# A change to a kernel

A Trainium2 kernel in raw Bass. Each change is traced through the code before it is run; then its result is given, and at the end why.

## The inputs

From the reference program:

~~~python
kernel_name = 'mk_seq_postln_d1_jaxref_r8_4d3ddc'
~~~

The reference program's inputs, by name, type and shape:

~~~text
L0_attn_x: float32 [16, 512, 128]
L0_attn_Wq: float32 [128, 128]
L0_attn_Wk: float32 [128, 128]
L0_attn_Wv: float32 [128, 128]
L0_attn_Wo: float32 [128, 128]
L0_attn_bo: float32 [128]
L0_ffn_gamma: float32 [128]
L0_ffn_beta: float32 [128]
L0_ffn_Wg: float32 [8, 128]
L0_ffn_W1: float32 [8, 128, 512]
L0_ffn_b1: float32 [8, 512]
L0_ffn_W2: float32 [8, 512, 128]
L0_ffn_b2: float32 [8, 128]
~~~

## The kernel

This version passes the check below. Parts that the changes do not touch are left out, as marked.

~~~python
from contextlib import ExitStack
import concourse.bass as bass
from concourse import mybir
F32 = mybir.dt.float32
F32R = mybir.dt.float32r
BF16 = mybir.dt.bfloat16
I32 = mybir.dt.int32
ALU = mybir.AluOpType
ACT = mybir.ActivationFunctionType
AX = mybir.AxisListType
P = 128
HD = 8
EPS = 1e-5
NEG = -1.0e30
SKIP = 1 << 24
ROW = 132
class At:
    def __init__(self, value, parity, loop):
        self.value, self.parity, self.loop = value, parity % 2, loop
    def plus(self, k):
        return At(self.value + k, self.parity + k, self.loop)
    def exists(self, n):
        return self.loop or 0 <= self.value < n
def wait_apart(eng, passed, sem, value):
    eng.wait_ge(sem, value)
    if not isinstance(value, int):
        eng.sem_inc(passed, 1)
def need(eng, sem, per, b, n, passed=None):
    if b.loop or b.value * per + n > 0:
        if passed is None:
            eng.wait_ge(sem, b.value * per + n)
        else:
            wait_apart(eng, passed, sem, b.value * per + n)
def build_program(nc, x, wq, wk, wv, wo, bo, gamma, beta, wg, w1, b1, w2, b2, out):
    NB, S, D = x.shape
    E, _, F = w1.shape
    NH = D // HD
    QB = S // P
    FC = F // P
    T = NB * S
    TOPK = 2
    REG = T + P
    NT = T * TOPK // P + E
    SCALE = float(HD) ** -0.5
    GH = 4
    UNITS = 3 * NH
    AUNITS = 3 * NH // 2
    ROUTE = 20
    RING = 8
    WEIGHTS = 6
    assert (S, D, NH, QB, FC, E) == (512, 128, 16, 4, 4, 8) and NB % 2 == 0 and NT % RING == 0
    x_rows = x.rearrange("b s d -> (b s) d")
    out_rows = out.rearrange("b s d -> (b s) d")
    rows_d = nc.dram_tensor("rows_d", (E * REG + E * P, ROW), F32, kind="Internal").ap()
    y_d = nc.dram_tensor("y_d", (T * TOPK, D), F32, kind="Internal").ap()
    qk_d = nc.dram_tensor("qk_d", (2, 2, 2, P, S), F32, kind="Internal").ap()
    att_d = nc.dram_tensor("att_d", (16, HD, NH, S // 16), F32, kind="Internal").ap()
    x2_d = nc.dram_tensor("x2_d", (T, D), F32, kind="Internal").ap()
    with ExitStack() as ctx:
        def sb(name, shape, dt=F32):
            return ctx.enter_context(nc.sbuf_tensor(name, shape, dt))
        def pb(name, shape):
            return ctx.enter_context(nc.psum_tensor(name, shape, F32))
        sems = {}
        def sem(name):
            if name not in sems:
                sems[name] = ctx.enter_context(nc.semaphore(name))
            return sems[name]
        kside = sb("kside", [P, 2, NH // GH, S], F32R)
        qside = sb("qside", [P, 2, NH // GH, S], F32R)
        probs = sb("probs", [P, 8, 1280])
        vpad = sb("vpad", [P, 2, QB, NH, 32])
        xin = sb("xin", [P, 2, QB, D])
        xbo = sb("xbo", [P, 2, QB, D])
        xt = sb("xt", [P, S])
        qhl = sb("qhl", [P, 2, S], F32R)
        khl = sb("khl", [P, 2, S], F32R)
        ucp = sb("ucp", [P, S])
        urec = sb("urec", [P, QB, 8])
        att = sb("att", [P, QB, D])
        attt = sb("attt", [P, S])
        rows16 = sb("rows16", [P, S])
        ysum = sb("ysum", [P, QB, D])
        x1 = sb("x1", [P, QB, D])
        x2 = sb("x2", [P, QB, D])
        xc = sb("xc", [P, QB, D])
        xn = sb("xn", [P, 2, QB, TOPK, ROW])
        xnt = sb("xnt", [P, S])
        negmax = sb("negmax", [P, 2, QB, GH])
        mhl = sb("mhl", [P, QB, GH, 2], F32R)
        mt = sb("mt", [2 * GH, S])
        wq_s, wk_s, wv_s, wo_s = (sb(n, [P, D]) for n in ("wq_s", "wk_s", "wv_s", "wo_s"))
        wgt = sb("wgt", [P, E])
        bo_b, gam_b, bet_b = (sb(n, [P, D]) for n in ("bo_b", "gam_b", "bet_b"))
        ident = sb("ident", [P, P])
        identb = sb("identb", [P, P], BF16)
        maskb = sb("maskb", [P, P], BF16)
        lowerb = sb("lowerb", [P, P], BF16)
        onesb = sb("onesb", [P, P], BF16)
        stats = sb("stats", [P, 2, QB, 6])
        mv = sb("mv", [P, 2, QB, 2])
        rs = sb("rs", [P, 2, 6, QB])
        halfneg = sb("halfneg", [P, QB])
        lg = sb("lg", [P, QB, E])
        rt = sb("rt", [P, 12, QB, E])
        rv = sb("rv", [P, 8, QB])
# ... lines 107 to 119 left out
        w2_s = probs[:, :, :].rearrange("p r n -> p (r n)")[:, E * F:2 * E * F].rearrange(
            "p (e c d) -> p e c d", e=E, c=FC)
        w1_t = sb("w1_t", [P, 2, F])
        b1_s = sb("b1_s", [P, E, FC])
        b1_r = sb("b1_r", [E * FC, P])
# ... lines 125 to 142 left out
        ps_s = pb("ps_s", [P, 2, 512])
        ps_a = pb("ps_a", [P, 4, 512])
        ps_v = pb("ps_v", [P, 512])
        ps_m = pb("ps_m", [P, 512])
        QSTART = [0, P, 2 * P, 3 * P]
        PCOL = {0: 0, 1: 512, 3: 896, 2: 1024}
        PER = {"xT": 1, "qT": 1, "kT": 1, "v": 1, "mT": 4, "uT": 2, "aT": 1, "wo": 1, "nT": 1}
        MISC = {0: ("xT", 1, 0), 1: ("mT", 0, 1), 2: ("kT", 1, 0), 3: ("qT", 1, 0), 4: ("v", 1, 0),
                5: ("mT", 0, 2), 6: ("uT", -1, 1), 7: ("aT", -1, 0), 9: ("mT", 0, 3), 10: ("nT", -2, 0),
                12: ("wo", -1, 0), 13: ("mT", 1, 0), 14: ("uT", 0, 0)}
        LG_STEP, RK_STEP = 12, 4
        in_spare = ps_a[:, 2, 3 * P:3 * P + (QB + 1) * E]
        IN_TURN = [MISC[h] for h in sorted(MISC)]
        PARTS, SPARE, MSTEP = 4, 3, 16
        HROWS = PARTS * HD
        PLACED = (16 * 4, 16 * 3)
        def ready(stage):
            return sem("ready_" + stage)
        def freed(stage):
            return sem("freed_" + stage)
        def iterations(eng, body, first=-1):
            for i in range(first, 3):
                body(At(i, i, False))
            with eng.Fori(3, NB - 4, 2) as r:
                body(At(r, 1, True))
                body(At(r + 1, 0, True))
            for i in range(NB - 3, NB + 3):
                body(At(i, i, False))
        def tiles(eng, body):
            for t in range(RING):
                body(0, t)
            with eng.Fori(RING, NT - 2 * RING + 1, RING) as j:
                for t in range(RING):
                    body(j, t)
            for t in range(RING):
                body(NT - RING, t)
        def wait_from(eng, s, j, n):
            if isinstance(j, int) and j + n <= 0:
                return
            eng.wait_ge(s, j + n)
        def across(t, *shape):
            return t.unsqueeze(1).broadcast_to([P, *shape, t.shape[-1]])
        def along(t, n):
            return t.unsqueeze(len(t.shape)).broadcast_to([*t.shape, n])
        def place_max(act, b, g):
            if not b.exists(NB):
                return
            need(act, freed("mT"), 4, b, g + 1, sem("act_passed"))
            act.dma_start(qside[SPARE:P:MSTEP, b.parity, g, :].bitcast(F32), mt[:, :]).then_inc(
                sem("max_placed"), 16)
        def store_side(sp, b, side, what, hl):
            name = "qk"[what]
            if hl == 0:
                need(sp, sem(name + "_high"), 1, b, 1, sem("sp_passed"))
                need(sp, sem(name + "_placed"), PLACED[what], b, -PLACED[what], sem("sp_passed"))
            else:
                need(sp, freed(name + "T"), 1, b, 1, sem("sp_passed"))
            sp.dma_start(qk_d[b.parity, what, hl], side[:, hl, :].bitcast(F32)).then_inc(
                sem(f"{name}_stored{hl}"), 16)
        def place_side(sp, b, what, hl):
            name = "qk"[what]
            need(sp, sem(f"{name}_stored{hl}"), 16, b, 16, sem("sp_passed"))
            for part in range(3):
                if ((0, 0, 1), (0, 1, 0))[what][part] != hl:
                    continue
                to = (qside, kside)[what]
                of = qk_d[b.parity, what, hl].rearrange("(g x) n -> x g n", x=GH * HD)
                sp.dma_start(to[part:P:PARTS, b.parity, :, :].bitcast(F32), of).then_inc(sem(name + "_placed"), 16)
        def body_sp(sp, i):
            nxt, prev, ahead = i.plus(1), i.plus(-1), i.plus(2)
            if ahead.exists(NB):
                need(sp, sem("xbo_ready"), 1, i, 1, sem("sp_passed"))
                need(sp, ready("xT"), 1, i, 1, sem("sp_passed"))
                sp.dma_start(xin[:, ahead.parity], x_rows[bass.ds(ahead.value * S, S), :].rearrange(
                    "(i p) d -> p i d", p=P)).then_inc(sem(f"x_in{ahead.parity}"), 16)
            if nxt.exists(NB):
                if not i.loop and i.value < 1:
                    sp.wait_ge(sem(f"kside_ones{nxt.parity}"), 16 * 2)
                    sp.wait_ge(sem("qside_zero"), nxt.parity + 1)
                need(sp, sem("scores_ready"), UNITS, i, 0, sem("sp_passed"))
                if i.exists(NB):
                    need(sp, sem("max_scores"), AUNITS, i, 1, sem("sp_passed"))
                sp.dma_start(qside[SPARE:P:MSTEP, nxt.parity, :, :].bitcast(F32),
                             kside[SPARE + PARTS:P:MSTEP, nxt.parity, :, :].bitcast(F32)).then_inc(sem("q_placed"), 16)
                store_side(sp, nxt, khl, 1, 0)
                store_side(sp, nxt, khl, 1, 1)
                place_side(sp, nxt, 1, 0)
                store_side(sp, nxt, qhl, 0, 0)
                store_side(sp, nxt, qhl, 0, 1)
                place_side(sp, nxt, 1, 1)
                place_side(sp, nxt, 0, 0)
                place_side(sp, nxt, 0, 1)
            if prev.plus(-1).exists(NB):
                b = prev.plus(-1)
                need(sp, sem("x2_ready"), 1, b, 1, sem("sp_passed"))
                sp.dma_start(x2_d[bass.ds(b.value * S, S), :].rearrange("(i p) d -> p i d", p=P),
                             x2[:, :, :]).then_inc(sem("x2_stored"), 16)
            if prev.exists(NB):
                need(sp, freed("aT"), 1, prev, 1, sem("sp_passed"))
                need(sp, sem("rows16_in"), 16, prev, 0, sem("sp_passed"))
                for d in range(HD):
                    sp.dma_start(att_d[:, d].rearrange("r h o -> h r o"),
                                 attt[d:P:HD, :].rearrange("h (r o) -> h r o", r=16)).then_inc(sem("att_stored"), 16)
                need(sp, sem("att_stored"), 16 * HD, prev, 16 * HD, sem("sp_passed"))
                need(sp, ready("wo"), 1, prev, 0, sem("sp_passed"))
                sp.dma_start(rows16[:, :], att_d.rearrange("r d h o -> (r d) (h o)")).then_inc(sem("rows16_in"), 16)
        block = ctx.enter_context(nc.Block())
        @block.sync
        def _(sp):
            sp.dma_start(xin[:, 0], x_rows[0:S, :].rearrange("(i p) d -> p i d", p=P)).then_inc(sem("x_in0"), 16)
            def load_heads(t, w, done):
                for k in range(2):
                    for p2 in range(2):
                        n = (8 * k + 4 * p2) * HD
                        of = w[:, 64 * k:64 * k + 64].rearrange("r (j p d) -> r p j d", j=GH, p=2)[:, p2]
                        sp.dma_start(t[:, n:n + GH * HD].rearrange("r (j d) -> r j d", j=GH), of).then_inc(
                            sem(done), 16)
            def place_ones(par):
                for half in range(2):
                    sp.dma_start(kside[SPARE:P:MSTEP, par, 2 * half:2 * half + 2, :].bitcast(F32),
                                 w1_t[0:2 * GH, :, :]).then_inc(sem(f"kside_ones{par}"), 16)
            load_heads(wk_s, wk, "head_weights")
            load_heads(wq_s, wq, "head_weights")
            load_heads(wv_s, wv, "head_weights")
            sp.wait_ge(sem("ones_ready"), 1)
            sp.wait_ge(sem("kside_zero0"), 1)
            place_ones(0)
            sp.dma_start(wo_s[:], wo).then_inc(sem("weights_in"), 16)
            body_sp(sp, At(-1, 1, False))
            for t, w in ((bo_b, bo), (gam_b, gamma), (bet_b, beta)):
                sp.dma_start(t[:], w.unsqueeze(0).broadcast_to([P, D])).then_inc(sem("weights_in"), 16)
            sp.dma_start(wgt[:, :], wg.rearrange("e d -> d e"),
                         allow_slow_non_contiguous=True).then_inc(sem("weights_in"), 16)
            sp.dma_start(b1_r[:, :], b1.rearrange("e (c p) -> (e c) p", p=P)).then_inc(sem("weights_in"), 16)
            sp.wait_ge(sem("kside_zero1"), 1)
# ... lines 278 to 282 left out
            def body(i):
                if not i.loop and i.value == NB + 1:
                    sp.wait_ge(sem("pv_done"), 4 * NB)
                    sp.dma_start(w1_s, w1.rearrange("e p f -> p e f")).then_inc(sem("experts_in"), 16)
                    sp.dma_start(b2_b, b2.unsqueeze(0).broadcast_to([P, E, D])).then_inc(sem("experts_in"), 16)
                    for e in range(E):
                        sp.dma_start(w2_s[:, e], w2[e].rearrange("(c p) d -> p c d", p=P)).then_inc(
                            sem("experts_in"), 16)
                body_sp(sp, i)
            iterations(sp, body, first=0)
            sp.wait_ge(sem("ends_ready"), 1)
            for e in range(E):
                row = sp.value_load(cnt_i[0:1, 2, e:e + 1], min_val=0, max_val=E * REG - P)
                sp.dma_start(rows_d[bass.ds(row, P), :], zrow[:, :]).then_inc(sem("pad_tiles"), 16)
            sp.wait_ge(sem("plan_ready"), 1)
            sp.wait_ge(sem("rows_sent"), 16 * TOPK * QB * NB)
            sp.wait_ge(sem("pad_tiles"), 16 * 2 * E)
            def load_tile(j, t):
                row = sp.value_load(plan_i[0:1, 0, bass.ds(j + t, 1)], min_val=0, max_val=(E * REG + E * P - P))
                sp.dma_start(xs[:, t, :], rows_d[bass.ds(row, P), :]).then_inc(sem(f"tile_in{t}"), 16)
            for t in range(RING):
                load_tile(0, t)
# ... lines 305 to 311 left out
            def load_last(b, r):
                sp.dma_start(y_t[:, r].rearrange("p (i n) -> p i n", i=QB),
                             y_d[bass.ds(b * (S * TOPK), S * TOPK), :].rearrange(
                                 "(i p k) d -> p i (k d)", p=P, k=TOPK)).then_inc(sem(f"y_in{r}"), 16)
                sp.dma_start(x2_t[:, r].rearrange("p (i n) -> p i n", i=QB),
                             x2_d[bass.ds(b * S, S), :].rearrange("(i p) d -> p i d", p=P)).then_inc(
                                 sem(f"y_in{r}"), 16)
            def store_last(b, r):
                wait_apart(sp, sem("sp_passed"), sem("o_ready"), b + 1)
                sp.dma_start(out_rows[bass.ds(b * S, S), :].rearrange("(i p) d -> p i d", p=P),
                             o_t[:, r]).then_inc(sem(f"stored{r}"), 16)
# ... lines 323 to 332 left out
                sp.wait_ge(sem(f"stored{r}"), 16 * (NB // 4))
        @block.gpsimd
        def _(pool):
            chain = [0]
            def link(ins):
                chain[0] += 1
                ins.then_inc(sem("pool_chain"), 1)
                pool.wait_ge(sem("pool_chain"), chain[0])
            pool.memset(ident[:], 0.0)
            pool.memset(identb[:], 0.0)
            pool.memset(onesb[:], 1.0)
            pool.memset(maskb[:], 0.0)
            pool.memset(halfneg[:], -0.5)
            link(pool.memset(lowerb[:], 0.0))
            for m in (ident, identb):
                pool.affine_select(out=m[:], in_=m[:], pattern=[[-1, P]], compare_op=ALU.not_equal, fill=1.0,
                                   base=0, channel_multiplier=1)
            pool.affine_select(out=maskb[:], in_=maskb[:], pattern=[[-1, P]], compare_op=ALU.is_ge, fill=NEG,
                               base=0, channel_multiplier=1)
            pool.affine_select(out=lowerb[:], in_=lowerb[:], pattern=[[-1, P]], compare_op=ALU.is_ge,
                               fill=1.0, base=0, channel_multiplier=1).then_inc(sem("consts"), 1)
            pool.memset(qside[:, 0].bitcast(F32), 0.0).then_inc(sem("qside_zero"), 1)
            pool.memset(vpad[:, 0], 0.0)
            link(pool.memset(vpad[:, 1], 0.0))
            vh = vpad[:, :, :, :, :].rearrange("p a b (k g j) c -> p (a b k) g j c", k=2, g=2)
            pool.memset(vh[:, :, 0, :, 8:16], 1.0)
            pool.memset(vh[:, :, 1, :, 24:32], 1.0).then_inc(sem("vpad_set"), 1)
            pool.iota(wtab_i[:], pattern=[[0, QB], [-1, E]], base=E, channel_multiplier=0)
            pool.iota(used_i[:], pattern=[[REG, E]], base=0, channel_multiplier=0)
            pool.iota(dest_i[:], pattern=[[TOPK * P, QB], [1, TOPK]], base=0, channel_multiplier=TOPK)
            pool.iota(tile_i[:], pattern=[[1, NT]], base=0, channel_multiplier=0)
            pool.memset(xn[:], 0.0)
            link(pool.memset(zrow[:], 0.0))
            pool.tensor_copy(wtab[:], wtab_i[:])
            pool.tensor_copy(used[:], used_i[:])
            pool.tensor_copy(first_row[:], used_i[:])
            pool.tensor_copy(tile_f[:], tile_i[:])
            pool.tensor_copy(dest[:], dest_i[:])
            link(pool.memset(zrow[:, D:D + 1].bitcast(I32), SKIP))
            pool.memset(onehot[:], 0.0).then_inc(sem("zrow_ready"), 1)
            pool.memset(qside[:, 1].bitcast(F32), 0.0).then_inc(sem("qside_zero"), 1)
            pool.memset(kside[:, 1].bitcast(F32), 0.0).then_inc(sem("kside_zero1"), 1)
            def body(i):
                nxt, prev, rb, late = i.plus(1), i.plus(-1), i.plus(-2), i.plus(-3)
                for h in range(NH):
                    if i.exists(NB):
                        need(pool, sem("exp_done"), UNITS, i, 3 * h + 2, sem("pool_passed"))
                        pr = probs[:, h % 8, :]
                        first = pr[:, 0:1024].rearrange("p (a n) -> p a n", a=2)[:, :, 0:P]
                        pool.affine_select(out=first, in_=first, pattern=[[0, 2], [1, P]],
                                           compare_op=ALU.is_ge, fill=0.0, base=0,
                                           channel_multiplier=-1).then_inc(sem("masked"), 1)
                        need(pool, sem("exp_done"), UNITS, i, 3 * h + 3, sem("pool_passed"))
                        last = pr[:, 896:1152].rearrange("p (a n) -> p a n", a=2)
                        pool.affine_select(out=last, in_=last, pattern=[[0, 2], [1, P]],
                                           compare_op=ALU.is_ge, fill=0.0, base=0,
                                           channel_multiplier=-1).then_inc(sem("masked"), 1)
                    if rb.exists(NB) and 7 <= h <= 9:
                        make_rows(pool, rb, h - 7)
# ... lines 392 to 417 left out
            def rstd(pool, b, which):
# ... lines 419 to 421 left out
                for k, step in enumerate((
# ... lines 423 to 431 left out
                    step().then_inc(sem(f"rstd{which}"), 1)
            def make_rows(pool, b, part):
                if part == 0:
                    need(pool, sem("xc_ready"), 1, b, 1, sem("pool_passed"))
                    pool.tensor_tensor(xc[:], xc[:], across(gam_b[:], QB), ALU.mult).then_inc(sem("xn_steps"), 1)
                if part == 1:
                    need(pool, ready("nT"), 1, b.plus(-1), 0, sem("pool_passed"))
# ... lines 439 to 448 left out
            def send(j, t):
                wait_apart(pool, sem("pool_passed"), sem("ys_ready"), j + (t + 1))
                pool.indirect_dma_start(
                    y_d, bass.IndirectOffsetOnAxis(ap=xs[:, t, D:D + 1].bitcast(I32), axis=0), ys[:, t, :], None,
                    bounds_check=T * TOPK - 1, oob_is_err=False).then_inc(sem(f"sent{t}"), 16)
            tiles(pool, send)
            def zrstd(b, r):
# ... lines 456 to 473 left out
        def _(act):
# ... lines 475 to 502 left out
            def copy_v(act, b):
                need(act, ready("v"), 1, b, 1)
                need(act, sem("pv_done"), 4, b.plus(-1), 0)
                if not b.loop and b.value == 0:
                    act.wait_ge(sem("vpad_set"), 1)
                of = ps_m[:].rearrange("p (a g j d) -> p a g j d", a=2 * QB, g=2, j=GH)
                to = vpad[:, b.parity].rearrange("p b (k g j) c -> p (b k) g j c", k=2, g=2)
                nc.scalar.activation(to[:, :, 0, :, 0:HD], of[:, :, 0], ACT.Copy)
                nc.scalar.activation(to[:, :, 1, :, 16:16 + HD], of[:, :, 1], ACT.Copy).then_inc(freed("v"), 1)
            def normalize(b, which, q, dst, src, done):
                if q == 0:
                    need(act, sem(f"rstd{which}"), 7, b, 7)
                ins = nc.scalar.activation(dst[:, q, :], src[:, q, :], ACT.Identity,
                                           bias=rs[:, which, 5, q:q + 1], scale=rs[:, which, 3, q:q + 1])
                if q == QB - 1:
                    ins.then_inc(sem(done), 1)
            def copy_u(act, b, k):
                need(act, sem("pv_done"), 4, b, 2 * k + 2)
                need(act, ready("uT"), 2, b, k)
                nc.scalar.activation(ucp[:], ps_v[:], ACT.Copy).then_inc(sem("u_copied"), 1)
# ... lines 523 to 561 left out
            def hidden(j, t):
                e = act.value_load(plan_i[0:1, 1, bass.ds(j + t, 1)], min_val=0, max_val=E - 1)
                act.wait_ge(sem("h_ready"), j + (t + 1))
                wait_from(act, sem("y_ready"), j, t - 3)
                for c in range(FC):
                    ins = nc.scalar.activation(ht[:, t % 4, c, :], ps_a[:, t % 4, c * P:(c + 1) * P],
                                               ACT.Gelu_apprx_tanh,
                                               bias=b1_s[:, bass.ds(e, 1), c:c + 1].rearrange("p a b -> p (a b)"))
                ins.then_inc(sem("ht_ready"), 1)
            tiles(act, hidden)
            def last_norm(b, r):
                act.wait_ge(sem("zrstd"), b * 7 + 7 * (r + 1))
                if not isinstance(b, int):
                    act.wait_ge(sem(f"stored{r}"), b * 4)
                for q in range(QB):
                    ins = nc.scalar.activation(o_t[:, r, q, :], z_t[:, r, q, :], ACT.Identity,
                                               bias=zrs[:, r, 5, q:q + 1], scale=zrs[:, r, 3, q:q + 1])
                ins.then_inc(sem("o_ready"), 1)
# ... lines 580 to 585 left out
        def _(pe):
            turn = {}
            def misc(i, name, off, place):
                b = i.plus(off)
                if not b.exists(NB):
                    return
                at = IN_TURN.index((name, off, place))
                for back in range(1, len(IN_TURN)):
                    n2, off2, place2 = IN_TURN[(at - back) % len(IN_TURN)]
                    b2_ = i.plus(off2 - (1 if at - back < 0 else 0))
                    if b2_.exists(NB):
                        need(pe, freed(n2), PER[n2], b2_, place2 + 1)
                        break
                stages[name](b, place).then_inc(ready(name), 1)
            def tr(src):
                for q in range(QB):
                    ins = pe.transpose(ps_m[:, q * P:(q + 1) * P], src(q), ident[:])
                return ins
            def st_xT(b, place):
                need(pe, sem(f"x_in{b.parity}"), 8, b, 16 - 8 * b.parity)
                return tr(lambda q: xin[:, b.parity, q, :])
            def st_kT(b, place):
                need(pe, freed("xT"), 1, b, 1)
                if not b.loop and b.value == 0:
                    pe.wait_ge(sem("head_weights"), 16 * 12)
                return pe.matmul(ps_m[:], wk_s[:], xt[:], start=True, stop=True)
            def st_qT(b, place):
                return pe.matmul(ps_m[:], wq_s[:], xt[:], start=True, stop=True)
            def st_v(b, place):
                for q in range(QB):
                    ins = pe.matmul(ps_m[:, q * P:(q + 1) * P], xt[:, q * P:(q + 1) * P], wv_s[:],
                                    start=True, stop=True)
                return ins
            def st_mT(b, g):
                need(pe, sem("max_split"), 8, b, 2 * g + 2)
                for q in range(QB):
                    ins = pe.transpose(ps_m[0:2 * GH, q * P:(q + 1) * P],
                                       mhl[:, q].bitcast(F32).rearrange("p a b -> p (a b)"), ident[:])
                return ins
            def st_uT(b, k):
                need(pe, sem("u_copied"), 2, b, k + 1)
                return tr(lambda q: ucp[:, q * P:(q + 1) * P])
            def st_aT(b, place):
                need(pe, freed("uT"), 2, b, 2)
                return tr(lambda q: att[:, q, :])
            def st_wo(b, place):
                need(pe, sem("rows16_in"), 16, b, 16)
                if not b.loop and b.value == 0:
                    pe.wait_ge(sem("weights_in"), 16 * WEIGHTS)
                for q in range(QB):
                    ins = pe.matmul(ps_m[:, q * P:(q + 1) * P], rows16[:, q * P:(q + 1) * P], wo_s[:],
                                    start=True, stop=True)
                return ins
            def st_nT(b, place):
                need(pe, sem("xn_steps"), 4, b, 4)
                return tr(lambda q: xn[:, b.parity, q, 0, 0:D])
            def spare(i, mb, h):
                b = i.plus(-2 if h == LG_STEP else -3)
                if h not in (LG_STEP, RK_STEP) or not b.exists(NB):
                    return
                if not mb.exists(NB):
                    pe.wait_ge(sem("max_taken"), AUNITS * NB)
                if h == LG_STEP:
                    need(pe, freed("nT"), 1, b, 1)
                    need(pe, sem("route"), ROUTE, b.plus(-1), 14)
                    for q in range(QB):
                        ins = pe.matmul(in_spare[:, q * E:(q + 1) * E], xnt[:, q * P:(q + 1) * P],
                                        wgt[:], start=True, stop=True)
                    ins.then_inc(ready("lg"), 1)
                    return
                need(pe, sem("route"), ROUTE, b, 12)
                pe.matmul(in_spare, lowerb[:], onehot[:].rearrange("p a e -> p (a e)"), start=True,
                          stop=False)
                for s in range(QB):
                    ins = pe.matmul(in_spare[:, (s + 1) * E:].rearrange("p (a e) -> p a e", e=E), onesb[:],
                                    across(onehot[:, s, :], QB - s), start=False, stop=(s == QB - 1))
                ins.then_inc(ready("rk"), 1)
            stages = dict(xT=st_xT, qT=st_qT, kT=st_kT, v=st_v, mT=st_mT, uT=st_uT, aT=st_aT, wo=st_wo,
                          nT=st_nT)
            def rows_of(h):
                return slice(HROWS * (h % GH), HROWS * (h % GH + 1))
            def scores(i, h, u):
                if not i.exists(NB):
                    return
                g, n = h // GH, 3 * h + u
                if h % GH == 0 and u == 0:
                    need(pe, sem("max_placed"), 16 * 4, i, 16 * (g + 1))
                need(pe, sem("exp_done"), UNITS, i, n - 1)
                for kb, q0, c0 in (((0, 0, 0),), ((1, P, P),), ((3, 2 * P, 0), (2, 2 * P, 2 * P)))[u]:
                    ins = pe.matmul(ps_s[:, n % 2, c0:c0 + S - q0],
                                    kside[rows_of(h), i.parity, g, kb * P:(kb + 1) * P],
                                    qside[rows_of(h), i.parity, g, q0:S], start=True, stop=True)
                ins.then_inc(sem("scores_ready"), 1)
            def maxima(b, n, i, h):
                if not b.exists(NB):
                    if n % 3 == 1:
                        spare(i, b, h)
                    return
                if n == 0:
                    need(pe, sem("q_placed"), PLACED[0], b, PLACED[0])
                    need(pe, sem("k_placed"), PLACED[1], b, PLACED[1])
                need(pe, sem("max_taken"), AUNITS, b, n - 1)
                if n % 3 == 1:
                    spare(i, b, h)
                blocks = (((3, S, 0),), ((2, 3 * P, 0),), ((0, 2 * P, 0), (1, 2 * P, 2 * P)))[n % 3]
                for s in range(2):
                    h = 2 * (n // 3) + s
                    to = ps_a[:, 2 * (n % 2) + s, :]
                    for qb, nk, c0 in blocks:
                        pe.matmul(to[:, c0:c0 + nk], qside[rows_of(h), b.parity, h // GH, qb * P:(qb + 1) * P],
                                  kside[rows_of(h), b.parity, h // GH, 0:nk], start=(c0 == 0), stop=False)
                for s in range(2):
                    to = ps_a[:, 2 * (n % 2) + s, :]
                    if n % 3 == 2:
                        ins = pe.matmul(to.rearrange("p (a n) -> p a n", n=P)[:, 0:QB:QB - 1, :], identb[:],
                                        across(maskb[:], 2), start=False, stop=True)
                    else:
                        c1 = (QB - 1 - n % 3) * P
                        ins = pe.matmul(to[:, c1:c1 + P], identb[:], maskb[:], start=False, stop=True)
                ins.then_inc(sem("max_scores"), 1)
            def values(b, g, kbs):
                if not b.exists(NB):
                    return
                if kbs[0] == 0:
                    need(pe, sem("masked"), 2 * NH, b, 2 * GH * (g + 1))
                    if g == 0:
                        need(pe, freed("v"), 1, b, 1)
                    if g % 2 == 0:
                        need(pe, sem("u_copied"), 2, b, g // 2)
                for kb in kbs:
                    for j in range(GH):
                        h = GH * g + j
                        c = PCOL[kb]
                        ins = pe.matmul(ps_v[32 * j:32 * j + 32, kb * P:S], vpad[:, b.parity, kb, h, :],
                                        probs[:, h % 8, c:c + S - kb * P],
                                        start=(g % 2 == 0 and kb == 0), stop=(g % 2 == 1 and kb == kbs[-1] == 2),
                                        skip_group_check=True)
                if kbs[-1] == 2:
                    ins.then_inc(sem("pv_done"), 1)
            pe.wait_ge(sem("consts"), 1)
            def body(i):
                for h in range(NH):
                    mb, mg = (i, h // 4 + 2) if h < 8 else (i.plus(1), h // 4 - 2)
                    mu = 6 * mg + 3 * (h % 4 // 2)
                    scores(i, h, 0)
                    maxima(mb, mu + (2 if h % 2 else 0), i, h)
                    scores(i, h, 1)
                    if h in MISC:
# ... lines 734 to 742 left out
            pe.wait_ge(sem("route"), ROUTE * NB)
            pe.transpose(ps_m[:, 0:E * FC], b1_r[:, :], ident[0:E * FC, 0:E * FC]).then_inc(sem("b1_turned"), 1)
            pe.wait_ge(sem("b1_ready"), 1)
            pe.wait_ge(sem("plan_ready"), 1)
            pe.wait_ge(sem("experts_in"), 16 * (E + 2))
            def turn_tile(j, t):
                pe.wait_ge(sem(f"tile_in{t % RING}"), j * (16 // RING) + 16 * (t // RING + 1))
                wait_from(pe, sem("xst_ready"), j, t - 1)
                to = (ps_m, ps_v)[t % 2]
                pe.transpose(to[:, 0:P], xs[:, t % RING, 0:D], ident[:]).then_inc(sem("tile_turned"), 1)
            def first_product(j, t):
                pe.wait_ge(sem("xst_ready"), j + (t + 1))
                pe.wait_ge(sem("w1_ready"), j + (t + 1))
                wait_from(pe, sem("ht_ready"), j, t - 3)
                for c in range(FC):
                    ins = pe.matmul(ps_a[:, t % 4, c * P:(c + 1) * P], w1_t[:, t % 2, c * P:(c + 1) * P],
                                    xst[:, t % 4, :], start=True, stop=True)
                ins.then_inc(sem("h_ready"), 1)
            def second_product(j, t):
                e = pe.value_load(plan_i[0:1, 1, bass.ds(j + t, 1)], min_val=0, max_val=E - 1)
                pe.wait_ge(sem("ht_ready"), j + (t + 1))
                wait_from(pe, sem("ys_ready"), j, t - 1)
                for c in range(FC):
                    ins = pe.matmul(ps_s[:, t % 2, 0:D], ht[:, t % 4, c, :],
                                    w2_s[:, bass.ds(e, 1), c, :].rearrange("p a d -> p (a d)"),
                                    start=(c == 0), stop=(c == FC - 1))
                ins.then_inc(sem("y_ready"), 1)
            def tile(j, t):
                last = isinstance(j, int) and j + t == NT - 1
                first_product(j, t)
                if not (isinstance(j, int) and j + t >= NT - 2):
                    turn_tile(j, t + 2)
                if not (isinstance(j, int) and j + t == 0):
                    second_product(j, t - 1)
                if last:
                    second_product(j, t)
            turn_tile(0, 0)
            turn_tile(0, 1)
            tiles(pe, tile)
        @block.vector
        def _(dve):
            dve.memset(w1_t[0:2 * GH, :, :], 1.0).then_inc(sem("ones_ready"), 1)
            dve.memset(kside[:, 0].bitcast(F32), 0.0).then_inc(sem("kside_zero0"), 1)
            def maximum(b, n, part):
                if not b.exists(NB):
                    return
                need(dve, sem("max_scores"), AUNITS, b, n + 1)
                qb, nk, c0 = (((3, S, 0),), ((2, 3 * P, 0),), ((1, 2 * P, 2 * P), (0, P, 0)))[n % 3][part]
                s = 2 * (n // 3 % 2)
                ins = nc.vector.tensor_reduce(
                    negmax[:, n // 6 % 2, qb, s:s + 2], ps_a[:, 2 * (n % 2):2 * (n % 2) + 2, c0:c0 + nk], AX.X, ALU.max,
                    negate=True)
                if n % 3 < 2 or part == 1:
                    ins.then_inc(sem("max_taken"), 1)
            def split_max(b, g, low):
                if not b.exists(NB):
                    return
                if not low:
                    need(dve, sem("max_taken"), AUNITS, b, 6 * (g + 1))
                    need(dve, ready("mT"), 4, b, g)
                    nc.vector.tensor_copy(mhl[:, :, :, 0], negmax[:, g % 2]).then_inc(sem("max_split"), 1)
                else:
                    need(dve, sem("max_split"), 8, b, 2 * g + 1)
                    nc.vector.tensor_tensor(mhl[:, :, :, 1], negmax[:, g % 2], mhl[:, :, :, 0].bitcast(F32),
                                            ALU.subtract).then_inc(sem("max_split"), 1)
            def copy_max(b, g):
                if not b.exists(NB):
                    return
                need(dve, ready("mT"), 4, b, g + 1)
                need(dve, sem("max_placed"), 64, b, 16 * g)
                nc.vector.tensor_copy(mt[:], ps_m[0:2 * GH, :]).then_inc(freed("mT"), 1)
            def low_part(b, side, name, high, stage):
                need(dve, sem(high), 1, b, 1)
                nc.vector.tensor_tensor(side[:, 1], ps_m[:], side[:, 0].bitcast(F32),
                                        ALU.subtract).then_inc(freed(stage), 1)
            def divide(b, k, second):
                of = ps_m[:].rearrange("p (q a c) -> p q a c", q=QB, c=16)
                if not second:
                    need(dve, ready("uT"), 2, b, k + 1)
                    nc.vector.reciprocal(urec[:], of[:, :, :, 8]).then_inc(sem("recip"), 1)
                else:
                    need(dve, sem("recip"), 2, b, k + 1)
                    need(dve, ready("aT"), 1, b, 0)
                    nc.vector.tensor_tensor(att[:, :, 64 * k:64 * k + 64].rearrange("p q (a d) -> p q a d", d=HD),
                                            of[:, :, :, 0:HD], along(urec[:], HD), ALU.mult).then_inc(freed("uT"), 1)
            def statistics(b, which, src):
                for q in range(QB):
                    ins = nc.vector.bn_stats(stats[:, which, q, :], src[:, q, :])
                ins.then_inc(sem("stats"), 1)
            def aggregate(b, which):
                need(dve, sem("stats"), 2, b, which + 1, sem("dve_passed"))
                for q in range(QB):
                    ins = nc.vector.bn_aggr(mv[:, which, q, :], stats[:, which, q, :])
                ins.then_inc(sem(f"var{which}"), 1)
            V = nc.vector
            best, d_best, z, e2, c1, v2, c2 = (rv[:, k] for k in (0, 3, 6, 4, 1, 2, 5))
            eq1, diff, ex, w1c, m1, rest, eq2, w2c, m2, place, p1, p2 = (rt[:, k] for k in range(12))
            def g(b, k):
                return gates[:, bass.ds(b.value * QB, QB), k]
            ROUTING = [
# ... lines 843 to 868 left out
            def route(b, n):
# ... lines 870 to 886 left out
                ROUTING[n](b)[-1].then_inc(sem("route"), 1)
            def rows_of(b):
                if not b.exists(NB):
                    return
                need(dve, sem("route"), ROUTE, b, 15)
                with nc.allow_low_precision(reason="row numbers, whole and under 2**24"):
                    V.tensor_reduce(slot[:, b.parity, 0], p1, AX.X, ALU.add)
                    V.tensor_reduce(slot[:, b.parity, 1], p2, AX.X, ALU.add).then_inc(sem("slot_ready"), 1)
# ... lines 895 to 960 left out
            step = [0]
            def link(ins):
                step[0] += 1
                ins.then_inc(sem("plan_steps"), 1)
                dve.wait_ge(sem("plan_steps"), step[0])
# ... lines 966 to 991 left out
            def weights(j, t):
                e = dve.value_load(plan_i[0:1, 1, bass.ds(j + t, 1)], min_val=0, max_val=E - 1)
                wait_from(dve, sem("h_ready"), j, t - 1)
                V.tensor_copy(w1_t[:, t % 2, :],
                              w1_s[:, bass.ds(e, 1), :].rearrange("p a f -> p (a f)")).then_inc(sem("w1_ready"), 1)
            def turned(j, t):
                dve.wait_ge(sem("tile_turned"), j + (t + 1))
                wait_from(dve, sem("h_ready"), j, t - 3)
                V.tensor_copy(xst[:, t % 4, :], (ps_m, ps_v)[t % 2][:, 0:P]).then_inc(sem("xst_ready"), 1)
            def result(j, t):
                e = dve.value_load(plan_i[0:1, 1, bass.ds(j + t, 1)], min_val=0, max_val=E - 1)
                dve.wait_ge(sem("y_ready"), j + (t + 1))
                before = j * (16 // RING) + 16 * (t // RING)
                if not (isinstance(j, int) and before <= 0):
                    dve.wait_ge(sem(f"sent{t % RING}"), before)
                V.tensor_tensor(ys[:, t % RING, :], ps_s[:, t % 2, 0:D],
                                b2_b[:, bass.ds(e, 1), :].rearrange("p a d -> p (a d)"),
                                ALU.add).then_inc(sem("ys_ready"), 1)
            def tile(j, t):
                at = j + t if isinstance(j, int) else None
                if at is None or at < NT - 1:
                    weights(j, t + 1)
                if at is None or at < NT - 2:
                    turned(j, t + 2)
                if at is None or at >= 1:
                    result(j, t - 1)
                if at == NT - 1:
                    result(j, t)
# ... lines 1020 to 1023 left out
            def add_choice(b, r, k):
# ... lines 1025 to 1032 left out
                for q in range(QB):
                    gate = gates[:, bass.ds(b * QB + (r * QB + q), 1), k]
                    ins = V.scalar_tensor_tensor(out=z_t[:, r, q, :], in0=yt[:, q, k, :], scalar=gate,
                                                 in1=z_t[:, r, q, :] if k else xt2[:, q, :],
                                                 op0=ALU.mult, op1=ALU.add)
                ins.then_inc(sem("z_done" if k else "z_half"), 1)
            def last_statistics(b, r):
                dve.wait_ge(sem("z_done"), b + (r + 1))
                for q in range(QB):
                    ins = V.bn_stats(zst[:, r % 4, q, :], z_t[:, r % 4, q, :])
                ins.then_inc(sem("zstats"), 1)
            def last_aggregate(b, r):
                wait_apart(dve, sem("dve_passed"), sem("zstats"), b + (r + 1))
                for q in range(QB):
                    ins = V.bn_aggr(zmv[:, r % 4, q, :], zst[:, r % 4, q, :])
                ins.then_inc(sem("zvar"), 1)
            def last_sum(b, r):
                first = isinstance(b, int) and b + r == 0
                add_choice(b, r, 0)
                if not first:
                    last_statistics(b, r - 1)
                add_choice(b, r, 1)
                if not first:
                    last_aggregate(b, r - 1)
# ... lines 1057 to 1063 left out
def kernel(**inputs):
# ... lines 1065 to 1071 left out
    args = [nc.dram_tensor(n, arrays[n].shape, mybir.dt.from_np(arrays[n].dtype), kind="ExternalInput").ap()
            for n in names]
    out = nc.dram_tensor("out", arrays[names[0]].shape, F32, kind="ExternalOutput").ap()
# ... lines 1075 to 1077 left out
~~~

## The check

Each version is built for the chip and then run in the instruction-level simulator with its race detector on. The run must end, and the outputs must be finite and agree with the reference within bounds. A version can fail by a data race, a semaphore race, a deadlock, NaN or inf, wrong values, a read of memory that it has not written, or a refusal by the build. The simulator fills memory that was never written with NaN and refuses most reads of bytes that still belong to an earlier tile.

## Change 1, to the kernel above

~~~diff
--- before.py
+++ after.py
@@ -66,7 +66,7 @@
             if name not in sems:
                 sems[name] = ctx.enter_context(nc.semaphore(name))
             return sems[name]
-        kside = sb("kside", [P, 2, NH // GH, S], F32R)
+        kside = sb("kside", [P, 2, 2, NH // GH, S], F32R)
         qside = sb("qside", [P, 2, NH // GH, S], F32R)
         probs = sb("probs", [P, 8, 1280])
         vpad = sb("vpad", [P, 2, QB, NH, 32])
@@ -87,14 +87,15 @@
         xn = sb("xn", [P, 2, QB, TOPK, ROW])
         xnt = sb("xnt", [P, S])
         negmax = sb("negmax", [P, 2, QB, GH])
-        mhl = sb("mhl", [P, QB, GH, 2], F32R)
+        mhl = sb("mhl", [P, QB, 2, 2, 2], F32R)
         mt = sb("mt", [2 * GH, S])
         wq_s, wk_s, wv_s, wo_s = (sb(n, [P, D]) for n in ("wq_s", "wk_s", "wv_s", "wo_s"))
         wgt = sb("wgt", [P, E])
         bo_b, gam_b, bet_b = (sb(n, [P, D]) for n in ("bo_b", "gam_b", "bet_b"))
         ident = sb("ident", [P, P])
-        identb = sb("identb", [P, P], BF16)
-        maskb = sb("maskb", [P, P], BF16)
+        diagb = sb("diagb", [P, 3 * P // 2], BF16)
+        pastb = sb("pastb", [P, 3 * P // 2], BF16)
+        pasth = sb("pasth", [P, 3 * P // 2], BF16)
         lowerb = sb("lowerb", [P, P], BF16)
         onesb = sb("onesb", [P, P], BF16)
         stats = sb("stats", [P, 2, QB, 6])
@@ -153,9 +154,9 @@
         LG_STEP, RK_STEP = 12, 4
         in_spare = ps_a[:, 2, 3 * P:3 * P + (QB + 1) * E]
         IN_TURN = [MISC[h] for h in sorted(MISC)]
-        PARTS, SPARE, MSTEP = 4, 3, 16
-        HROWS = PARTS * HD
-        PLACED = (16 * 4, 16 * 3)
+        HALF = P // 2
+        RSTEP, SPARE, MSTEP = 8, 6, 16
+        PLACED = (16 * 7, 16 * 6)
         def ready(stage):
             return sem("ready_" + stage)
         def freed(stage):
@@ -205,9 +206,11 @@
             for part in range(3):
                 if ((0, 0, 1), (0, 1, 0))[what][part] != hl:
                     continue
-                to = (qside, kside)[what]
-                of = qk_d[b.parity, what, hl].rearrange("(g x) n -> x g n", x=GH * HD)
-                sp.dma_start(to[part:P:PARTS, b.parity, :, :].bitcast(F32), of).then_inc(sem(name + "_placed"), 16)
+                of = qk_d[b.parity, what, hl].rearrange("(g e y) n -> e y g n", e=2, y=2 * HD)
+                for e in range(2):
+                    row = 2 * part + e
+                    to = kside[row:P:RSTEP, b.parity, e] if what else qside[row:P:RSTEP, b.parity]
+                    sp.dma_start(to.bitcast(F32), of[e]).then_inc(sem(name + "_placed"), 16)
         def body_sp(sp, i):
             nxt, prev, ahead = i.plus(1), i.plus(-1), i.plus(2)
             if ahead.exists(NB):
@@ -217,13 +220,13 @@
                     "(i p) d -> p i d", p=P)).then_inc(sem(f"x_in{ahead.parity}"), 16)
             if nxt.exists(NB):
                 if not i.loop and i.value < 1:
-                    sp.wait_ge(sem(f"kside_ones{nxt.parity}"), 16 * 2)
+                    sp.wait_ge(sem(f"kside_ones{nxt.parity}"), 16 * 8)
                     sp.wait_ge(sem("qside_zero"), nxt.parity + 1)
                 need(sp, sem("scores_ready"), UNITS, i, 0, sem("sp_passed"))
                 if i.exists(NB):
                     need(sp, sem("max_scores"), AUNITS, i, 1, sem("sp_passed"))
                 sp.dma_start(qside[SPARE:P:MSTEP, nxt.parity, :, :].bitcast(F32),
-                             kside[SPARE + PARTS:P:MSTEP, nxt.parity, :, :].bitcast(F32)).then_inc(sem("q_placed"), 16)
+                             kside[SPARE + 1:P:MSTEP, nxt.parity, 0].bitcast(F32)).then_inc(sem("q_placed"), 16)
                 store_side(sp, nxt, khl, 1, 0)
                 store_side(sp, nxt, khl, 1, 1)
                 place_side(sp, nxt, 1, 0)
@@ -258,9 +261,12 @@
                         sp.dma_start(t[:, n:n + GH * HD].rearrange("r (j d) -> r j d", j=GH), of).then_inc(
                             sem(done), 16)
             def place_ones(par):
-                for half in range(2):
-                    sp.dma_start(kside[SPARE:P:MSTEP, par, 2 * half:2 * half + 2, :].bitcast(F32),
-                                 w1_t[0:2 * GH, :, :]).then_inc(sem(f"kside_ones{par}"), 16)
+                for e in range(2):
+                    for half in range(2):
+                        row = SPARE + MSTEP * (4 * half + 2 * e)
+                        for g in range(0, NH // GH, 2):
+                            sp.dma_start(kside[row:row + MSTEP + 1:MSTEP, par, e, g:g + 2].bitcast(F32),
+                                         w1_t[0:2, :, :]).then_inc(sem(f"kside_ones{par}"), 16)
             load_heads(wk_s, wk, "head_weights")
             load_heads(wq_s, wq, "head_weights")
             load_heads(wv_s, wv, "head_weights")
@@ -339,16 +345,24 @@
                 ins.then_inc(sem("pool_chain"), 1)
                 pool.wait_ge(sem("pool_chain"), chain[0])
             pool.memset(ident[:], 0.0)
-            pool.memset(identb[:], 0.0)
+            pool.memset(diagb[:], 0.0)
             pool.memset(onesb[:], 1.0)
-            pool.memset(maskb[:], 0.0)
+            pool.memset(pastb[:], 0.0)
+            pool.memset(pasth[:], 0.0)
             pool.memset(halfneg[:], -0.5)
             link(pool.memset(lowerb[:], 0.0))
-            for m in (ident, identb):
-                pool.affine_select(out=m[:], in_=m[:], pattern=[[-1, P]], compare_op=ALU.not_equal, fill=1.0,
-                                   base=0, channel_multiplier=1)
-            pool.affine_select(out=maskb[:], in_=maskb[:], pattern=[[-1, P]], compare_op=ALU.is_ge, fill=NEG,
+            pool.affine_select(out=ident[:], in_=ident[:], pattern=[[-1, P]], compare_op=ALU.not_equal, fill=1.0,
                                base=0, channel_multiplier=1)
+            mid = diagb[:, HALF:2 * HALF]
+            link(pool.affine_select(out=mid, in_=mid, pattern=[[-1, HALF]], compare_op=ALU.not_equal, fill=1.0,
+                                    base=0, channel_multiplier=1))
+            pool.affine_select(out=mid, in_=mid, pattern=[[-1, HALF]], compare_op=ALU.not_equal, fill=1.0,
+                               base=-HALF, channel_multiplier=1)
+            pool.affine_select(out=pastb[:], in_=pastb[:], pattern=[[-1, 3 * HALF]], compare_op=ALU.is_ge, fill=NEG,
+                               base=HALF, channel_multiplier=1)
+            link(pool.affine_select(out=pasth[:], in_=pasth[:], pattern=[[-1, 3 * HALF]], compare_op=ALU.is_ge,
+                                    fill=NEG, base=0, channel_multiplier=1))
+            pool.tensor_copy(pastb[HALF:P, :], pasth[HALF:P, :])
             pool.affine_select(out=lowerb[:], in_=lowerb[:], pattern=[[-1, P]], compare_op=ALU.is_ge,
                                fill=1.0, base=0, channel_multiplier=1).then_inc(sem("consts"), 1)
             pool.memset(qside[:, 0].bitcast(F32), 0.0).then_inc(sem("qside_zero"), 1)
@@ -620,7 +634,7 @@
                 need(pe, sem("max_split"), 8, b, 2 * g + 2)
                 for q in range(QB):
                     ins = pe.transpose(ps_m[0:2 * GH, q * P:(q + 1) * P],
-                                       mhl[:, q].bitcast(F32).rearrange("p a b -> p (a b)"), ident[:])
+                                       mhl[:, q].bitcast(F32).rearrange("p a b c -> p (a b c)"), ident[:])
                 return ins
             def st_uT(b, k):
                 need(pe, sem("u_copied"), 2, b, k + 1)
@@ -662,8 +676,8 @@
                 ins.then_inc(ready("rk"), 1)
             stages = dict(xT=st_xT, qT=st_qT, kT=st_kT, v=st_v, mT=st_mT, uT=st_uT, aT=st_aT, wo=st_wo,
                           nT=st_nT)
-            def rows_of(h):
-                return slice(HROWS * (h % GH), HROWS * (h % GH + 1))
+            def half_of(h):
+                return slice(HALF * (h % 2), HALF * (h % 2 + 1))
             def scores(i, h, u):
                 if not i.exists(NB):
                     return
@@ -673,8 +687,8 @@
                 need(pe, sem("exp_done"), UNITS, i, n - 1)
                 for kb, q0, c0 in (((0, 0, 0),), ((1, P, P),), ((3, 2 * P, 0), (2, 2 * P, 2 * P)))[u]:
                     ins = pe.matmul(ps_s[:, n % 2, c0:c0 + S - q0],
-                                    kside[rows_of(h), i.parity, g, kb * P:(kb + 1) * P],
-                                    qside[rows_of(h), i.parity, g, q0:S], start=True, stop=True)
+                                    kside[half_of(h), i.parity, h % GH // 2, g, kb * P:(kb + 1) * P],
+                                    qside[half_of(h), i.parity, g, q0:S], start=True, stop=True)
                 ins.then_inc(sem("scores_ready"), 1)
             def maxima(b, n, i, h):
                 if not b.exists(NB):
@@ -688,20 +702,26 @@
                 if n % 3 == 1:
                     spare(i, b, h)
                 blocks = (((3, S, 0),), ((2, 3 * P, 0),), ((0, 2 * P, 0), (1, 2 * P, 2 * P)))[n % 3]
-                for s in range(2):
-                    h = 2 * (n // 3) + s
-                    to = ps_a[:, 2 * (n % 2) + s, :]
-                    for qb, nk, c0 in blocks:
-                        pe.matmul(to[:, c0:c0 + nk], qside[rows_of(h), b.parity, h // GH, qb * P:(qb + 1) * P],
-                                  kside[rows_of(h), b.parity, h // GH, 0:nk], start=(c0 == 0), stop=False)
-                for s in range(2):
-                    to = ps_a[:, 2 * (n % 2) + s, :]
-                    if n % 3 == 2:
-                        ins = pe.matmul(to.rearrange("p (a n) -> p a n", n=P)[:, 0:QB:QB - 1, :], identb[:],
-                                        across(maskb[:], 2), start=False, stop=True)
-                    else:
-                        c1 = (QB - 1 - n % 3) * P
-                        ins = pe.matmul(to[:, c1:c1 + P], identb[:], maskb[:], start=False, stop=True)
+                e, g = n // 3 % 2, n // 6
+                for qb, nk, c0 in blocks:
+                    for half in range(2):
+                        rows = half_of(half)
+                        pe.matmul(ps_a[:, 2 * (n % 2) + half, c0:c0 + nk],
+                                  qside[rows, b.parity, g, qb * P:(qb + 1) * P],
+                                  kside[rows, b.parity, e, g, 0:nk], start=(c0 == 0), stop=False)
+                for c in range(2):
+                    at = HALF * (1 - c)
+                    for half in range(2):
+                        rows = half_of(half)
+                        to = ps_a[:, 2 * (n % 2) + half, :]
+                        past = pastb[rows, at:at + P]
+                        if n % 3 == 2:
+                            to = to.rearrange("p (a n) -> p a n", n=P)[:, 0:QB:QB - 1, :]
+                            past = past.unsqueeze(1).broadcast_to([HALF, 2, P])
+                        else:
+                            c1 = (QB - 1 - n % 3) * P
+                            to = to[:, c1:c1 + P]
+                        ins = pe.matmul(to, diagb[rows, at:at + P], past, start=False, stop=(c == 1))
                 ins.then_inc(sem("max_scores"), 1)
             def values(b, g, kbs):
                 if not b.exists(NB):
@@ -794,17 +814,19 @@
                     negate=True)
                 if n % 3 < 2 or part == 1:
                     ins.then_inc(sem("max_taken"), 1)
+            def mhl_of(hl):
+                return mhl[:, :, :, :, hl].rearrange("p q f e -> p q e f")
             def split_max(b, g, low):
                 if not b.exists(NB):
                     return
                 if not low:
                     need(dve, sem("max_taken"), AUNITS, b, 6 * (g + 1))
                     need(dve, ready("mT"), 4, b, g)
-                    nc.vector.tensor_copy(mhl[:, :, :, 0], negmax[:, g % 2]).then_inc(sem("max_split"), 1)
+                    nc.vector.tensor_copy(mhl_of(0), negmax[:, g % 2].rearrange("p q (e f) -> p q e f", e=2)).then_inc(sem("max_split"), 1)
                 else:
                     need(dve, sem("max_split"), 8, b, 2 * g + 1)
-                    nc.vector.tensor_tensor(mhl[:, :, :, 1], negmax[:, g % 2], mhl[:, :, :, 0].bitcast(F32),
-                                            ALU.subtract).then_inc(sem("max_split"), 1)
+                    nc.vector.tensor_tensor(mhl_of(1), negmax[:, g % 2].rearrange("p q (e f) -> p q e f", e=2),
+                                            mhl_of(0).bitcast(F32), ALU.subtract).then_inc(sem("max_split"), 1)
             def copy_max(b, g):
                 if not b.exists(NB):
                     return
~~~

### Trace

1. Hunks in order.
- `kside` gains an axis `e`: [P,2,2,4,512] F32R.
- `mhl` becomes [P,QB,2,2,2]; `identb`, `maskb` give way to `diagb`, `pastb`, `pasth` [P,192] bf16.
- `HALF`=64, `RSTEP`=8, `SPARE`=6, `PLACED`=(112,96).
- `place_side`: two DMAs per part, rows `2*part+e` step 8.
- `kside_ones` wait 128; zero source `kside[7:P:16, par, 0]`.
- `place_ones`: 8 DMAs.
- Pool builds the new masks.
- `st_mT` rearrange; `half_of`; `scores` and `maxima` contract over 64 rows; `ps_a` matmul order changes.
- `split_max` writes through `mhl_of`.

2. Space. `kside` grows from 16 to 32 KiB per partition. Printed tiles in KiB: kside 32, qside 16, probs 40, vpad 16, xin 4, xbo 4, xt 2, qhl 4, khl 4, nine 2 KiB tiles (ucp, att, attt, rows16, ysum, x1, x2, xc, xnt) 18, xn 8.25, mt 2, four weights 2, three broadcasts 1.5, ident 0.5, bf16 masks 1.6, w1_t 4, small tiles about 3. Sum near 163, against about 208 usable by the Trainium skill page "SBUF — State Buffer". The allocations at lines 107-119 and 125-142 are left out, so the total cannot be closed; they would need over 45 KiB to overflow.

3. Semaphore counts. For q, the tuple (0,0,1) gives 3 parts × 2 DMAs = 6, plus the zeroing DMA: 7×16 = 112 = `PLACED[0]`. For k: 6×16 = 96. `place_ones`: 2×2×2 = 8 DMAs = 128. `maxima` waits `b*112+112`, the full count for batch b: 112 at b=0, 224 at b=1. `store_side` waits `b*112-112`, all placements of b-2, the last reader of `qk_d[b.parity]`. Can batch b's increments fill the count for an earlier wait? PE's wait for batch nxt-1 precedes its `max_scores` increments, and SP needs `max_scores >= i*24+1` before issuing for nxt. That gate is unchanged and the counts scale with it.

4. Row layout. The qk_d row is x = 32g+16e+y, y<16, stored at partition 8y+2·part+e: 16 rows, and `row:P:8` has 16 partitions. Shape [16,4,512] on both sides. The old layout had head j=h%4 of a group at x=8j+d, so j = 2e + y//8 and half f = y//8 (partitions 64f upward). `scores` uses half `h%2` and `e = h%4//2`: j = 2e+f matches. Among rows ≡ 0..5 mod 8, `kside[...,e]` is written only on rows ≡ e, 2+e, 4+e mod 8; the rest of them is zero from `dve.memset(kside[:, 0])` and `pool.memset(kside[:, 1])`, which cover the new axis. So the other head's q rows in the same half meet zeros. Products are qh·kh, qh·kl, ql·kh, as before.

5. Max rows. `qside[6:P:16]` rows 6+16m take `mt` row m, m = 4f+2e+hl by the `mhl` order (f e hl). Rows m=0..3 lie at 6..54 (half 0), m=4..7 at 70..118 (half 1). Ones: row = 6+16(4·half+2e), slice `row:row+17:16` gives m and m+1; the largest is 102:119, rows 102 and 118. Destination [2,2,512] equals `w1_t[0:2,:,:]`. Rows ≡ 6 mod 8 are never touched by placements (0..5), so no write overlaps. `negmax` index is s+bank with s = 2·(n//3%2) = 2e, so (e f); `mhl_of` permutes f,e to e,f. Consistent. The zero source rows 7+16m of `kside[..,0]` are never written after the memset, which is ordered through `kside_zero` → `place_ones` → `kside_ones` wait. Rows 7 and 14, 15 mod 16 of `qside` keep their memset zero.

6. Operand legality. Partition starts are 0 or 64 for both matmul operands. `mhl_of` has three free dims. `pool.tensor_copy(pastb[64:128], pasth[64:128])` is SBUF only, same partitions.

7. Mask values. The keep condition is base + p − j ≥ 0. `diagb[p, 64+p%64] = 1`. For p<64, `pastb[p,j]=0` iff j ≤ p+64; for p≥64 (from `pasth`) iff j ≤ p, i.e. j ≤ r+64 with r = p−64. c=0, at=64: lhsT column m = r is one, output row r gets NEG where n+64 > r+64, n>r. c=1, at=0: output row m=64+r gets NEG where n > r+64 = m. Causal mask correct for both halves.

8. PSUM groups and banks. n=0 uses banks 0,1 of `ps_a`; n=1 banks 2,3; n=2 banks 0,1 with `start` on c0=0 and the c0=256 block overwriting cleared columns. Each bank still has one `start`. Half 0 is row tile 0-63 and always writes bank 2(n%2); half 1 writes the next bank, masks included, so concurrent row tiles in one unit never share a bank. In `scores`, u=2 writes both blocks from the same row tile. Across units, `ps_s[:, n%2]` reuse waits `exp_done >= n-1`, and `ps_a` reuse waits `max_taken >= n-1`, both downstream of completion. `spare` writes bank 2 columns 384-424 with full rows just before the n%3==1 matmuls on columns 0-384; that adjacency existed with 32-row tiles, and here a 64-row tile follows; the row ranges overlap, so they are not disjoint row tiles, and matmuls complete in program order by the Trainium skill page "TensorE: Matmul & The Clock Gate".

9. Pool ordering. All memsets precede `link(pool.memset(lowerb))`; the wait covers the last instruction, and each core runs its share in order. First `mid` select is linked before the second reads it. Then `pastb` select (unlinked), `pasth` select (linked, waited), then `tensor_copy(pastb[64:128])`. Is the write-after-write on `pastb[64:128]` ordered? The wait on the `pasth` select's completion follows the `pastb` select in each core's FIFO; the Trainium skill page "GPSIMD Engine Reference" says core k serves partitions 16k..16k+15 of every instruction and completion needs all eight cores with writes landed. The link closes it, in the same pattern as the memsets. The copy reads `pasth` after the link.

10. Visibility to PE. `consts` is incremented by the `lowerb` select, issued after the copy and the second `mid` select; every core has finished those before its share of `lowerb`. `pe.wait_ge(sem("consts"), 1)` precedes all use of `diagb` and `pastb`.

11. Left-out uses. `identb` or `maskb` might appear in omitted lines; those are marked untouched and are not guessed at. The call `place_ones(1)` is likewise in lines 278-282, and its count of 128 follows from the function.

12. Weighing. No count, index or mask disagrees. Open risks are the unclosed SBUF total and the two row tiles running concurrently into neighbouring banks. The riskiest new access is the interleaved half-0/half-1 matmuls in `maxima`, closed by `ps_a[:, 2 * (n % 2) + half, ...]` giving each row tile its own bank. The forecast is a pass.

Verdict before the run: it passes the check (chance of passing: 72 in 100).

### Result

The version failed with a data race.

~~~text
RaceCondition: Serialization hazard (Pool instruction with Q7 core 0 reading SBUF partitions 64-79 then Pool instruction with Q7 core 4 reading SBUF partitions 64-79): the earlier instruction is Pool instruction #18 and engine Pool is only synchronized with Pool instructions through #17 when the current instruction issues; two Q7 cores both reading, or both writing, the same 16 SBUF partitions at the same time can corrupt data and hang the Pool engine (seen on trn2 hardware). Make the Pool engine wait for the earlier instruction's completion before it issues the current one.
Earlier instruction:
I-1191 :  PL TensorCopy wait:S[pool_chain]>=3 out=[dt.bfloat16@pastb_set+12288:[[192, 64], [1, 192]]] in=[dt.bfloat16@pasth_set+12288:[[192, 64], [1, 192]]] 
Current instruction:
I-1192 :  PL TensorScalarAffineSelect out=[dt.bfloat16@lowerb_set:[[128, 128], [1, 128]]] in=[R[Pool_val_1065353216_1193], dt.bfloat16@lowerb_set:[[128, 128], [1, 128]]] base=0 pattern=[[-1, 128]] channel_multiplier=1 compare_op=AluOpType.is_ge fill_value=nan  update:S[consts]++1
~~~

## Trying a fix

The message names two neighbouring Pool instructions. The earlier, #18, is the added `pool.tensor_copy(pastb[HALF:P, :], pasth[HALF:P, :])`, which waits for `pool_chain` at 3. The current one is the `lowerb` select, with no wait of its own. Cores are counted from the operand's start partition: in the copy, which starts at partition 64, core 0 serves 64-79; in the select, which starts at 0, core 4 does. Steps 9 and 10 took fixed ownership by core, so they saw a FIFO where two different cores meet. The third `link` covers Pool only through #17. The repair can make Pool wait for the copy before the select. `link` around the copy does this as the fourth count; a link on the select would come too late. No other printed Pool setup instruction starts off partition 0.

~~~diff
--- before.py
+++ after.py
@@ -363,5 +363,5 @@
             link(pool.affine_select(out=pasth[:], in_=pasth[:], pattern=[[-1, 3 * HALF]], compare_op=ALU.is_ge,
                                     fill=NEG, base=0, channel_multiplier=1))
-            pool.tensor_copy(pastb[HALF:P, :], pasth[HALF:P, :])
+            link(pool.tensor_copy(pastb[HALF:P, :], pasth[HALF:P, :]))
             pool.affine_select(out=lowerb[:], in_=lowerb[:], pattern=[[-1, P]], compare_op=ALU.is_ge,
                                fill=1.0, base=0, channel_multiplier=1).then_inc(sem("consts"), 1)
~~~

The copy now raises `pool_chain` to 4 and Pool waits for 4 before the `lowerb` select, so no two cores share partitions 64-79 or any later group. The third link already separates the copy from what precedes it. Later links take their counts from `chain[0]`, so they shift together, and `consts` still follows the masks. What remains is a later fault that the early stop hid, in the new placements, the 64-row matmuls or their values; the SBUF total was evidently accepted. Chance of passing: 88 in 100.

The patched version passed the check.

The run confirms that one wait after the copy clears the reported hazard and that no second fault lay behind it in the check; the patched version was not run on a chip. The patch cures the fault: Pool waits for the copy before the `lowerb` select issues. It keeps the whole change and gives up only the overlap of those two setup instructions. The printed code shows no other place to mend. The try's sentence on steps 9 and 10 needs a correction: step 9 never examined the copy with the `lowerb` select, and the order within each core that step 10 relied on holds without fixed ownership of partitions.

## Why change 1 failed

The deciding rule comes from the message: two cores both reading, or both writing, the same 16 partitions at once can corrupt data and hang Pool, even on different tensors. Consecutive Pool instructions are no barrier between the Q7 cores.

The `lowerb` select in the original kernel followed only full 128-partition instructions, so each core kept its partitions. The message cites harm seen on trn2 hardware; this pair on a chip is not run.

The trace in hindsight. Step 9 examined the copy only against what came before it: "The copy reads `pasth` after the link." Step 10 treated the next neighbour, the `lowerb` select, only for visibility to PE. Its sentence is about each core's own order; it does not ask whether another core reaches the same partitions at the same time. The mapping that step 9 gives for "every instruction" does not hold for an offset start, though step 9 needs it only for instructions that start at partition 0. Step 12 leaves the unlinked copy and the select behind it out of its open risks. Step 6 passed the copy as "same partitions".

The printed code showed the warning sign: the slice `HALF:P` starts off partition 0, and the copy is unlinked with a full-width Pool instruction behind it.

The counts of steps 3-5 recount correctly (112, 96, 128). Step 2's tiles sum to about 163 KiB as stated. The bank risk of steps 8 and 12 stands unchanged in the patched version, which passed; that settles nothing for the chip.

To carry over. When Pool compute instructions start at different partitions, count the Q7 cores from each operand's start. Where two different cores would both read, or both write, the same 16 partitions, check that Pool waits for the earlier instruction's completion before it issues the later one, even when they use different tensors. Look at the instructions both before and after the one that a change adds or moves.
